# A change to a kernel

A Trainium2 kernel in Tile. Each change is traced through the code before it is run; then its result is given, and at the end why.

## The inputs

From the reference program:

~~~python
kernel_name = 'mk_adaln_d1_jaxref_r4_884b7f'
~~~

The reference program's inputs, by name, type and shape:

~~~text
L0_attn_x: float32 [2, 1024, 512]
L0_attn_Wq: float32 [512, 2048]
L0_attn_Wk: float32 [512, 512]
L0_attn_Wv: float32 [512, 512]
L0_attn_Wo: float32 [2048, 512]
L0_ffn_w_gate_up: float32 [4096, 512]
L0_ffn_w_proj: float32 [512, 2048]
L0_c: float32 [2, 512]
L0_wmod: float32 [512, 3072]
~~~

## The kernel

This version passes the check below. Parts that the changes do not touch are left out, as marked.

~~~python
from contextlib import ExitStack
import concourse.bass as bass
import concourse.tile as tile
from concourse import mybir
from concourse.masks import make_identity
from concourse._compat import with_exitstack
F32 = mybir.dt.float32
F32R = mybir.dt.float32r
BF = mybir.dt.bfloat16
AF = mybir.ActivationFunctionType
ALU = mybir.AluOpType
AX = mybir.AxisListType
PSUM = bass.MemoryType.PSUM
DRAM = bass.MemoryType.DRAM
B, S, E = 2, 1024, 512
H, KVH, D = 32, 8, 64
G = H // KVH
HID = 2048
NT = B * S
EC = E // 128
FC = HID // 128
NEG = -3.0e38
F32_EPS = 1.1920928955078125e-07
class InOrder:
    def __init__(self, tc, eng, on):
        self.tc, self.eng, self.on = tc, eng, on
    def __getattr__(self, name):
        f = getattr(self.eng, name)
        def call(*a, **k):
            ins = f(*a, **k)
            return self.tc.keep_in_program_order(ins) if self.on else ins
        return call
@with_exitstack
def block_kernel(ctx, tc, x, wq, wk, wv, wo, wgu, wpj, cin, wmod, cos, sin, out):
# ... lines 35 to 40 stand in the diff
    dram = ctx.enter_context(tc.tile_pool(name="dram", bufs=1, space=DRAM))
    ps = ctx.enter_context(tc.tile_pool(name="ps", bufs=1, space=PSUM))
    def stile(name):
        return ps.tile([128, 512], F32, name=name, tag="s", bufs=3)
    def xtile(shape, name):
        return ps.tile(shape, F32, name=name, tag="x", bufs=4)
    def otile(name):
        return ps.tile([128, 512], F32, name=name, tag="o", bufs=1)
    ident = const.tile([128, 128], F32, name="ident")
    make_identity(nc, ident)
    cmask = const.tile([128, 512], F32, name="cmask")
    P.memset(cmask, 0.0)
    P.affine_select(out=cmask[:, 384:512], in_=cmask[:, 384:512], pattern=[[-1, 128]],
                    compare_op=ALU.is_ge, fill=NEG, base=0, channel_multiplier=1)
    ones = const.tile([128, 64], F32, name="ones")
    P.memset(ones, 1.0)
    gones = const.tile([128, 128], BF, name="gones")
    P.memset(gones, 0.0)
    P.memset(gones[0:64, 0:64], 1.0)
    P.memset(gones[64:128, 64:128], 1.0)
    mhalf = const.tile([128, 4], F32, name="mhalf")
    P.memset(mhalf, -0.5)
    modT = const.tile([128, 4, EC, B], F32, name="modT")
    sc = const.tile([128, EC, B], F32, name="sc")
# ... lines 65 to 242 stand in the diff
            def value():
                V.tensor_tensor(st["s"], st["s"], st["a"], ALU.add)
# ... lines 245 to 251 stand in the diff
            return load, cast, scale, pick, diff, value, masked, signed, store
        qwork = []
        for n in range(4):
            for k in range(EC):
                for o in range(2):
                    qwork.append((wgu[k * 128:(k + 1) * 128, o * HID + n * 512:o * HID + n * 512 + 512],
                                  gus[n][:, :, k, o, :].rearrange("f p c -> p f c")))
        qwork += [(wpj[k * 128:(k + 1) * 128, :], pjs[k][:, :]) for k in range(FC)]
        units = [(b, g, i) for b in range(B) for g in range(KVH) for i in range(NI)]
        st_k, st_v, st_w, st_u = {}, {}, {}, {}
        def load_unit(u):
            b, g, i = units[u]
            if (b, g) not in st_k:
                k1 = kp.tile([128, S], F32R, name="k1")
                k2 = kp.tile([65, S], F32R, name="k2")
                kk = f32(ks[b][g // 4][:, g % 4, :])
                for c in range(2):
                    SY.dma_start(f32(k1[c * 64:c * 64 + 64, :]), kk[0:64])
                SY.dma_start(f32(k2[0:64, :]), kk[64:128])
                P.memset(f32(k2[64:65, :]), 1.0)
                st_k[(b, g)] = (k1, k2)
                if g % 2 == 0:
                    vt = kp.tile([128, S // 128, 128], F32, name="vt")
                    SY.dma_start(vt, vs[b * S:(b + 1) * S, g * 64:g * 64 + 128].rearrange("(t p) n -> p t n", p=128))
                    st_v[(b, g // 2)] = vt
            t1 = qp.tile([128, 4, 256], F32R, name="t1")
            t2 = qp.tile([65, 4, 256], F32R, name="t2")
            qq = f32(qs[b][g][:, :, i * 256:(i + 1) * 256])
            SY.dma_start(f32(t1), qq)
# ... lines 281 to 287 stand in the diff
            ws = st_w[(b, g)] if c == 0 else st_w[(b, g)][2]
            if c == 0:
                woH = wp.tile([128, 2, E], F32R, name="woH")
                woL = wp.tile([128, 2, E], F32R, name="woL")
                st_w[(b, g)] = (woH, woL, ws)
            woH, woL = st_w[(b, g)][:2]
            split(ws[:, c, :], woH[:, c, :], woL[:, c, :])
# ... lines 295 to 301 stand in the diff
            pm = xtile([128, 512], "pm")
            T.matmul(pm[:, :w], t1[:, h, s * 128:(s + 1) * 128], k1[:, lo * 128:hi * 128], start=True, stop=True)
# ... lines 304 to 323 stand in the diff
            b, g, i = units[u]
            k1, k2 = st_k[(b, g)][:2]
            t1, t2 = st_u[u]["t1"], st_u[u]["t2"]
            q0 = 128 if j == 2 * i + 1 else 0
            kk = slice(j * 128, (j + 1) * 128)
            p = stile("ps_").rearrange("p (b q) -> p b q", q=256)
            hs = slice(hp_ * 2, hp_ * 2 + 2)
            T.matmul(p[:, :, q0:], k1[:, kk], t1[:, hs, q0:], start=True, stop=False)
            T.matmul(p[:, :, q0:], k2[:, kk], t2[:, hs, q0:], start=False, stop=True)
            if hp_ == 0:
                st_u[u][j] = pp.tile([128, 4, 256], F32, name="e", tag="e", bufs=5)
            e = st_u[u][j]
            A.activation(e[:, hs, q0:], p[:, :, q0:], AF.Exp, scale=0.125)
            if j >= 2 * i and hp_ == 1:
                P.affine_select(out=e[:, :, q0:q0 + 128], in_=e[:, :, q0:q0 + 128], pattern=[[0, 4], [1, 128]],
                                compare_op=ALU.is_ge, fill=0.0, base=0, channel_multiplier=-1)
        def av(u, j):
            b, g, i = units[u]
            d = st_u[u]
            e = d.pop(j)
# ... lines 344 to 350 stand in the diff
                T.matmul(d["po"][hp_ * 64:hp_ * 64 + 64, :, q0:], vv, e[:, hp_ * 2:hp_ * 2 + 2, q0:], start=(j == 0), stop=(j == last))
            acc = d["acc"]
            if j == last:
                d["on"] = tp.tile([128, 512], F32, name="on", bufs=4)
                A.activation(d["on"].rearrange("p (a q) -> p a q", q=256), d["po"], AF.Copy)
            if j == 0:
                d["e0"] = e
                return
            prev = d["e0"] if j == 1 else acc
            if j == 1 and last == 1:
                A.activation(acc[:, :, 0:128], prev[:, :, 0:128], AF.Copy)
            P.tensor_tensor(acc[:, 0:3, q0:], prev[:, 0:3, q0:], e[:, 0:3, q0:], ALU.add)
            return lambda: V.tensor_tensor(acc[:, 3, q0:], prev[:, 3, q0:], e[:, 3, q0:], ALU.add)
        def row_sums(u):
            d = st_u[u]
            pr = xtile([128, 512], "pr")
# ... lines 367 to 380 left out
            V.tensor_tensor(d["on"], d["on"], d["ri"], ALU.mult)
# ... lines 382 to 389 left out
        def project(u, s, part):
# ... lines 391 to 394 left out
                st_u[u]["pj"] = xtile([128, 512], "pj")
            pj = st_u[u]["pj"]
            terms = [(o_, w_, c) for o_, w_ in ((oH, woH), (oL, woH), (oH, woL)) for c in range(2)]
            for n in range(part * 3, part * 3 + 3):
                o_, w_, c = terms[n]
# ... lines 400 to 402 left out
            acc = oacc[b * 8 + 2 * i + s]
# ... lines 404 to 408 left out
        def residual(u):
            b, g, i = units[u]
            tt = b * 8 + 2 * i
            d = st_u[u]
            def load():
                d["xr"] = gp.tile([128, 2, E], F32, name="xr", bufs=2)
                SY.dma_start(d["xr"], x[tt * 128:(tt + 2) * 128, :].rearrange("(t p) e -> p t e", p=128))
            def gate(s):
                V.tensor_tensor(oacc[tt + s], oacc[tt + s], ga[:, b, :], ALU.mult)
            def add(s):
                V.tensor_tensor(oacc[tt + s], oacc[tt + s], d["xr"][:, s, :], ALU.add)
            def stats(s):
                if s == 0:
                    d["st"] = gp.tile([128, 2, 6], F32, name="st")
                    d["mv"] = gp.tile([128, 2, 2], F32, name="mv")
                V.bn_stats(d["st"][:, s, :], oacc[tt + s])
                V.bn_aggr(d["mv"][:, s, :], d["st"][:, s, :])
            def rstd():
                ve = gp.tile([128, 2], F32, name="ve")
                V.tensor_scalar(ve, d["mv"][:, :, 1], 1e-5, None, ALU.add)
                d["rs"] = gp.tile([128, 2], F32, name="rs")
                P.tensor_tensor(d["rs"], ve, mhalf[:, 0:2], ALU.pow)
            def norm(s):
                V.tensor_scalar(d["xr"][:, s, :], oacc[tt + s], d["mv"][:, s, 0:1], d["rs"][:, s:s + 1],
                                ALU.subtract, ALU.mult)
            c = [("n", load, 0)]
            for s in range(2):
                c += [("v", lambda s=s, f=f: f(s), 0.25) for f in (gate, add, stats)]
            c += [("v", rstd, 1), ("v", lambda: norm(0), 0.25), ("v", lambda: norm(1), 0.75)]
            return c
        def second_T(u, e):
            b, g, i = units[u]
            d = st_u[u]
# ... lines 442 to 451 stand in the diff
            seq += [(u, j) for j in range(2 * units[u][2] + 2)]
        LA = 2
        AHEAD = 3
        MD = 4
        work = []
        for u in range(len(units)):
            i = units[u][2]
            for s in range(2):
                n = 2 * i + s + 1
                chunks = [(0, n)] if n <= 4 else [(0, n // 2), (n // 2, n)]
                for h in range(4):
                    for c, (lo, hi) in enumerate(chunks):
                        work.append((u, (hi - lo) * 133 + 100, lambda a=(u, h, s, c, lo, hi): max_chunk(*a)))
            work.append((u, 70, lambda u=u: max_join(u)))
            work.append((u, 0, lambda u=u: max_end(u)))
# ... lines 467 to 472 left out
        def reload(cur):
            nonlocal loaded
            while loaded < len(units) and loaded <= cur + AHEAD:
                load_unit(loaded)
                loaded += 1
        def advance(step, cur):
            nonlocal credit
            rate, cum = 0, 0
            for n, (u, c, f) in enumerate(work):
                if u > cur + AHEAD:
                    break
                cum += c
                if n + 1 == len(work) or work[n + 1][0] != u:
                    rate = max(rate, cum / max(1, start[u] - 2 - step))
            credit = min(credit, 0) + rate / 3
            while work and credit > 0 and work[0][0] <= cur + AHEAD:
                u, c, f = work.pop(0)
# ... lines 490 to 497 stand in the diff
        def other(step):
            used = set()
            for q in sorted((q for q in queue if q[0] <= step), key=lambda q: q[0]):
                kind, f, gap = q[1][0]
                if kind not in used:
                    queue.remove(q)
                    f()
                    if len(q[1]) > 1:
                        chain(step + gap, q[1][1:])
                    if kind != "n":
# ... lines 508 to 516 stand in the diff
                reload(cur)
                if j == 0 and units[u][2] == 1:
                    load_wo(*units[u][:2])
                    chain(s + 5, [("v", lambda k=units[u][:2], c=c: split_wo(*k, c), 1) for c in range(2)])
                while u not in ended:
                    work.pop(0)[2]()
                scores(u, j, 0)
                advance(s, cur)
                other(s)
                scores(u, j, 1)
                advance(s, cur)
            other(s + 0.25)
            if LA <= s < len(seq) + LA:
                u, j = seq[s - LA]
                f = av(u, j)
                if f:
                    chain(s + 1, [("v", f, 0)])
                if j == 2 * units[u][2] + 1:
                    c = [("p", lambda u=u: row_sums(u), 2.25), ("v", lambda u=u: invert(u), 3),
                         ("v", lambda u=u: normalize(u), 1), ("n", lambda u=u: high(u), 1), ("v", lambda u=u: low(u), 1)]
# ... lines 537 to 637 stand in the diff
    import concourse.bacc as bacc
    from concourse.bass_utils import run_bass_kernel_spmd
    c_ = np.ascontiguousarray
    half = D // 2
    inv = (np.float32(1.0) / np.float32(10000.0) ** (np.arange(half, dtype=np.float32) / np.float32(half))).astype(np.float32)
    ang = np.arange(S, dtype=np.float32)[None, :] * np.tile(inv, 4)[:, None]
    vals = {
        "x": c_(np.asarray(L0_attn_x).reshape(NT, E)),
        "wq": c_(np.asarray(L0_attn_Wq).reshape(E, KVH, G, 2, half).transpose(0, 1, 3, 2, 4).reshape(E, H * D)),
        "wk": c_(np.asarray(L0_attn_Wk).reshape(E, 2, 4, 2, half).transpose(0, 1, 3, 2, 4).reshape(E, KVH * D)),
        "wv": c_(np.asarray(L0_attn_Wv)),
        "wo": c_(np.asarray(L0_attn_Wo).reshape(KVH, 2, 2, D, E).transpose(0, 2, 1, 3, 4).reshape(H * D, E)),
        "wgu": c_(np.asarray(L0_ffn_w_gate_up).T),
        "wpj": c_(np.asarray(L0_ffn_w_proj).T),
        "cin": c_(np.asarray(L0_c).T),
        "wmod": c_(np.asarray(L0_wmod)),
# ... lines 654 to 658 left out
    for name in _NAMES:
        a = vals[name]
        arrays[f"in_{name}"] = a
        args.append(nc.dram_tensor(f"in_{name}", a.shape, mybir.dt.from_np(a.dtype), kind="ExternalInput").ap())
    args.append(nc.dram_tensor("out_0", (NT, E), F32, kind="ExternalOutput").ap())
# ... lines 664 to 667 left out
~~~

## The check

Each version is built for the chip and then run in the instruction-level simulator with its race detector on. The run must end, and the outputs must be finite and agree with the reference within bounds. A version can fail by a data race, a semaphore race, a deadlock, NaN or inf, wrong values, a read of memory that it has not written, or a refusal by the build. The simulator fills memory that was never written with NaN and refuses most reads of bytes that still belong to an earlier tile. Tile gives a tile its slot at its first write; tiles of one tag take their slots in the order in which the code first writes them, while other ready work may be reordered; a deadlock over slots is found when the kernel is built. The race detector takes semaphore waits and drains, with what follows from them, as order. Queue order serves between TensorE's matmuls and transposes, except in the row-tile case below; on another engine it does not order a compute instruction's write after an earlier compute instruction's read, whatever the distance. It also counts as data races, when nothing orders them, two engines on one PSUM bank and 32-partition quadrant, reads included; two matmuls from different row tiles of one tiling mode into one bank and quadrant; and two Pool instructions in which different Q7 cores both read or both write the same 16 partitions, the cores being counted from each operand's start partition. A wait on an engine's compute instruction covers its earlier compute instructions. Most reads of SBUF or PSUM bytes last written under another tensor's name are refused, padding included.

## Change 1, to the kernel above

~~~diff
--- before.py
+++ after.py
@@ -35,6 +35,8 @@
     nc = tc.nc
     T = InOrder(tc, nc.tensor, True)
     V, A, P, SY = (InOrder(tc, e, False) for e in (nc.vector, nc.scalar, nc.gpsimd, nc.sync))
+    for e in (V, A, P, SY):
+        e.on = True
     def f32(ap):
         return ap.bitcast(F32)
     const = ctx.enter_context(tc.tile_pool(name="const", bufs=1, reuse_waits="tile"))
@@ -65,178 +67,267 @@
     qs = [[dram.tile([128, 4, S], F32R, name=f"qs{b}_{g}") for g in range(KVH)] for b in range(B)]
     ks = [[dram.tile([128, 4, S], F32R, name=f"ks{b}_{i}") for i in range(2)] for b in range(B)]
     vs = dram.tile([NT, KVH * D], F32, name="vs")
+    gates = [dram.tile([B, E], F32, name=f"gate{i}") for i in range(2)]
     gus = [dram.tile([4, 128, EC, 2, 128], F32R, name=f"gus{n}") for n in range(4)]
     pjs = [dram.tile([128, E], F32R, name=f"pjs{f}") for f in range(FC)]
     h2s = [dram.tile([2, 128, EC, 512], F32R, name=f"h2s{i}") for i in range(NT // 512)]
-    def norm_rows(xts, pool, xn):
-        n = len(xts)
-        st = pool.tile([128, n, 6], F32, name="st")
-        mv = pool.tile([128, n, 2], F32, name="mv")
-        for t in range(n):
-            V.bn_stats(st[:, t, :], xts[t])
-            V.bn_aggr(mv[:, t, :], st[:, t, :])
-        ve = pool.tile([128, n], F32, name="ve")
-        V.tensor_scalar(ve, mv[:, :, 1], 1e-5, None, ALU.add)
-        rs = pool.tile([128, n], F32, name="rs")
-        P.tensor_tensor(rs, ve, mhalf[:, 0:n], ALU.pow)
-        for t in range(n):
-            V.tensor_scalar(xn[:, t, :], xts[t], mv[:, t, 0:1], rs[:, t:t + 1], ALU.subtract, ALU.mult)
-    def modulate_T(b, xn, n, pool, si, hH, hL, e):
+    def transpose_x(xn, n, e):
         pt = xtile([128, n * 128], "pt")
         for t in range(n):
             T.transpose(pt[:, t * 128:(t + 1) * 128], xn[:, t, e * 128:(e + 1) * 128], ident)
-        h = pool.tile([128, n * 128], F32, name="h")
+        return pt
+    def modulate(b, pt, pool, si, hH, hL, e, eng):
+        h = pool.tile([128, pt.shape[1]], F32, name="h", bufs=2)
         V.tensor_scalar(h, pt, modT[:, si + 1, e, b:b + 1], modT[:, si, e, b:b + 1], ALU.mult, ALU.add)
         A.activation(hH[:, e, :], h, AF.Copy)
-        P.tensor_tensor(hL[:, e, :], h, f32(hH[:, e, :]), ALU.subtract)
-    def gate_rows(pool, dst, base):
-        for n in range(2):
-            nn = slice(n * 256, (n + 1) * 256)
-            wm = pool.tile([128, EC, 256], F32, name="wmg", tag="h2H")
-            SY.dma_start(wm, wmod[:, base + n * 256:base + n * 256 + 256].rearrange("(k p) n -> p k n", p=128))
-            for b in range(B):
-                pg = xtile([128, 256], "pg")
-                for k in range(EC):
-                    T.matmul(pg, sc[:, k, b:b + 1].broadcast_to([128, 128]), wm[:, k, :],
-                             start=(k == 0), stop=(k == EC - 1))
-                sg = pool.tile([128, 256], F32, name="sg")
-                V.tensor_scalar(sg, pg, 0.0, 2.0, ALU.is_ge, ALU.mult)
-                mg = pool.tile([128, 256], F32, name="mg")
-                A.activation(mg, pg, AF.Abs)
-                V.tensor_scalar(mg, mg, 0.25, None, ALU.max)
-                V.scalar_tensor_tensor(dst[:, b, nn], sg, -1.0, mg, ALU.add, ALU.mult)
+        eng.tensor_tensor(hL[:, e, :], h, f32(hH[:, e, :]), ALU.subtract)
+    def gate(i, pool, tag):
+        base = (2, 5)[i] * E
+        d = {}
+        def load():
+            d["w"] = [pool.tile([128, 2, E], F32, name="wmg", tag=tag, bufs=2) for _ in range(2)]
+            for n in range(2):
+                SY.dma_start(d["w"][n], wmod[n * 256:(n + 1) * 256, base:base + E].rearrange("(k p) n -> p k n", p=128))
+        def product():
+            pg = xtile([128, E], "pg")[0:B]
+            for k in range(EC):
+                T.matmul(pg, sc[:, k, :], d["w"][k // 2][:, k % 2, :], start=(k == 0), stop=(k == EC - 1))
+            sg, mg = d["w"][0][0:B, 0, :], d["w"][0][0:B, 1, :]
+            A.activation(mg, pg, AF.Abs)
+            V.tensor_scalar(sg, pg, 0.0, 2.0, ALU.is_ge, ALU.mult)
+        def floor():
+            mg = d["w"][0][0:B, 1, :]
+            V.tensor_scalar(mg, mg, 0.25, None, ALU.max)
+        def sign():
+            sg, mg = d["w"][0][0:B, 0, :], d["w"][0][0:B, 1, :]
+            V.scalar_tensor_tensor(sg, sg, -1.0, mg, ALU.add, ALU.mult)
+        def spread(dst):
+            SY.dma_start(gates[i][:, :], d["w"][0][0:B, 0, :])
+            SY.dma_start(dst, gates[i].rearrange("(o b) e -> o b e", o=1).broadcast_to([128, B, E]))
+        return load, product, floor, sign, spread
     def split(src, hi, lo):
         A.activation(hi, src, AF.Copy)
         V.tensor_tensor(lo, src, f32(hi), ALU.subtract)
-    with tc.tile_pool(name="wA", bufs=1, reuse_waits="tile") as wp, tc.tile_pool(name="xA", bufs=1, reuse_waits="tile") as xp, \
-            tc.tile_pool(name="hA", bufs=2, reuse_waits="tile") as hp, tc.tile_pool(name="tA", bufs=2, reuse_waits="tile") as tp:
-        ct = tp.tile([128, EC, B], F32, name="ct", bufs=1)
-        SY.dma_start(ct, cin.rearrange("(k p) b -> p k b", p=128))
-        A.activation(sc, ct, AF.Silu)
-        xts0 = xp.tile([128, 4, E], F32, name="xt", tag="xt")
-        SY.dma_start(xts0, x[0:512, :].rearrange("(t p) e -> p t e", p=128))
-        cs = wp.tile([128, S], F32, name="cs")
-        sn = wp.tile([128, S], F32, name="sn")
-        def mods(i):
-            src = (0, 1, 3, 4)[i]
-            pm = xtile([128, EC, B], "pm")
-            for e in range(EC):
-                if e % 2 == 0:
-                    wm = tp.tile([128, EC, 256], F32, name="wm", tag="stage")
-                    c0 = src * E + e * 128
-                    SY.dma_start(wm, wmod[:, c0:c0 + 256].rearrange("(k p) n -> p k n", p=128))
+    def pool(stack, name, bufs=1, **kw):
+        return stack.enter_context(tc.tile_pool(name=name, bufs=bufs, reuse_waits="tile", **kw))
+    left, right = ExitStack(), ExitStack()
+    lp, hp0 = pool(left, "lA"), pool(left, "h0A")
+    rp, hp1, tp = pool(right, "wA", side="right"), pool(right, "h1A", side="right"), pool(right, "tA", 2, side="right")
+    wH, wL = {}, {}
+    for n, p in (("wk", lp), ("wv", lp), ("wq", rp)):
+        width = 2048 if n == "wq" else 512
+        wH[n] = p.tile([128, EC, width], F32R, name=n + "H")
+        wL[n] = p.tile([128, EC, width], F32R, name=n + "L")
+    cs = rp.tile([128, S], F32, name="cs")
+    sn = rp.tile([128, S], F32, name="sn")
+    ct = lp.tile([128, EC, B], F32, name="ct")
+    SY.dma_start(ct, cin.rearrange("(k p) b -> p k b", p=128))
+    A.activation(sc, ct, AF.Silu)
+    def load_x(blk):
+        xt = lp.tile([128, 4, E], F32, name="xt")
+        for t in range(4):
+            SY.dma_start(xt[:, t, :], x[blk * 512 + t * 128:blk * 512 + t * 128 + 128, :])
+        st_x[blk] = dict(x=xt)
+    st_x = {}
+    staged = []
+    sources = [wmod[:, src * E + n * 256:src * E + n * 256 + 256] for src in (0, 1) for n in range(2)]
+    sources += [wq[:, n * 256:n * 256 + 256] for n in range(wq.shape[1] // 256)]
+    sources += [wmod[:, src * E + n * 256:src * E + n * 256 + 256] for src in (3, 4) for n in range(2)]
+    def stage():
+        if sources:
+            st = lp.tile([128, EC, 256], F32, name="stage", bufs=4)
+            SY.dma_start(st, sources.pop(0).rearrange("(k p) n -> p k n", p=128))
+            staged.append(st)
+    def mods(i):
+        pm = stile("pm")[:, 0:EC * B].rearrange("p (e b) -> p e b", b=B)
+        for n in range(2):
+            wm = staged.pop(0)
+            for e in (2 * n, 2 * n + 1):
                 for k in range(EC):
                     T.matmul(pm[:, e, :], wm[:, k, e % 2 * 128:e % 2 * 128 + 128], sc[:, k, :],
                              start=(k == 0), stop=(k == EC - 1))
-            if i % 2:
-                V.tensor_scalar(modT[:, i], pm, 1.0, None, ALU.add)
-            else:
-                V.tensor_copy(modT[:, i], pm)
-        mods(0)
-        mods(1)
-        wkH = wp.tile([128, EC, 512], F32R, name="wkH")
-        wkL = wp.tile([128, EC, 512], F32R, name="wkL")
-        wvH = wp.tile([128, EC, 512], F32R, name="wvH")
-        wvL = wp.tile([128, EC, 512], F32R, name="wvL")
-        wqH = wp.tile([128, EC, 2048], F32R, name="wqH")
-        wqL = wp.tile([128, EC, 2048], F32R, name="wqL")
-        SY.dma_start(cs, cos)
-        SY.dma_start(sn, sin)
-        def load_w(src, hi, lo):
-            for n in range(src.shape[1] // 256):
-                nn = slice(n * 256, (n + 1) * 256)
-                st = tp.tile([128, EC, 256], F32, name="st_w", tag="stage")
-                SY.dma_start(st, src[:, nn].rearrange("(k p) n -> p k n", p=128))
-                split(st, hi[:, :, nn], lo[:, :, nn])
-        load_w(wk, wkH, wkL)
-        load_w(wv, wvH, wvL)
-        load_w(wq, wqH, wqL)
-        mods(2)
-        mods(3)
-        def rope(hH, hL, wH, wL, c0, tok, dst):
-            pt = []
-            for half in range(2):
-                p = xtile([128, 512], "pqk") if half else stile("pqk")
-                pt.append(p)
-                cc = slice(c0 + half * 128, c0 + half * 128 + 128)
-                n = 0
-                for w_, h_ in ((wH, hH), (wH, hL), (wL, hH)):
-                    for k in range(EC):
-                        T.matmul(p, w_[:, k, cc], h_[:, k, :], start=(n == 0), stop=(n == 11))
-                        n += 1
-            c_, s_ = cs[:, tok:tok + 512], sn[:, tok:tok + 512]
-            a = tp.tile([128, 512], F32, name="ra")
-            bb = tp.tile([128, 512], F32, name="rb")
-            c = tp.tile([128, 512], F32, name="rc")
-            d = tp.tile([128, 512], F32, name="rd")
-            V.tensor_tensor(a, pt[0], c_, ALU.mult)
-            V.tensor_tensor(c, pt[0], s_, ALU.mult)
-            V.tensor_tensor(bb, pt[1], s_, ALU.mult)
-            V.tensor_tensor(d, pt[1], c_, ALU.mult)
-            P.tensor_tensor(a, a, bb, ALU.subtract)
-            P.tensor_tensor(c, c, d, ALU.add)
+            stage()
+        if i % 2:
+            V.tensor_scalar(modT[:, i], pm, 1.0, None, ALU.add)
+        else:
+            V.tensor_copy(modT[:, i], pm)
+    def load_w(name, src, i):
+        w = hp1.tile([128, EC, 512], F32R, name=("hH", "hL")[i])
+        first[name] = f32(w)
+        for n in range(2):
+            SY.dma_start(f32(w[:, :, n * 256:n * 256 + 256]), src[:, n * 256:n * 256 + 256].rearrange("(k p) n -> p k n", p=128))
+    first = {}
+    def split_w(name, n):
+        nn = slice(n * 256, n * 256 + 256)
+        if name == "wq":
+            st = staged.pop(0)
+        else:
+            st = first[name][:, :, nn]
+        split(st, wH[name][:, :, nn], wL[name][:, :, nn])
+        if name == "wq":
+            stage()
+    def stats(blk, t):
+        d = st_x[blk]
+        if t == 0:
+            d["st"] = lp.tile([128, 4, 6], F32, name="st", bufs=2)
+            d["mv"] = lp.tile([128, 4, 2], F32, name="mv", bufs=2)
+        V.bn_stats(d["st"][:, t, :], d["x"][:, t, :])
+        V.bn_aggr(d["mv"][:, t, :], d["st"][:, t, :])
+    def rstd(blk):
+        d = st_x[blk]
+        ve = lp.tile([128, 4], F32, name="ve")
+        V.tensor_scalar(ve, d["mv"][:, :, 1], 1e-5, None, ALU.add)
+        d["rs"] = lp.tile([128, 4], F32, name="rs", bufs=2)
+        P.tensor_tensor(d["rs"], ve, mhalf, ALU.pow)
+    def norm(blk, t):
+        d = st_x[blk]
+        V.tensor_scalar(d["x"][:, t, :], d["x"][:, t, :], d["mv"][:, t, 0:1], d["rs"][:, t:t + 1], ALU.subtract, ALU.mult)
+    def first_T(blk, e):
+        d = st_x[blk]
+        if e == 0:
+            d["h"] = [(hp0, hp1)[blk % 2].tile([128, EC, 512], F32R, name=n) for n in ("hH", "hL")]
+        d["pt"] = d.get("pt", {})
+        d["pt"][e] = transpose_x(d["x"], 4, e)
+    def first_h(blk, e):
+        d = st_x[blk]
+        modulate(blk // 2, d["pt"].pop(e), lp, 0, *d["h"], e, V if blk == 0 and e % 2 else P)
+    ropes = []
+    def rope_mm(blk, name, c0, dst, between=None):
+        hH, hL = st_x[blk]["h"]
+        pt = []
+        for half in range(2):
+            if half and between:
+                between()
+            p = xtile([128, 512], "pqk") if half else stile("pqk")
+            pt.append(p)
+            cc = slice(c0 + half * 128, c0 + half * 128 + 128)
+            n = 0
+            for w_, h_ in ((wH[name], hH), (wH[name], hL), (wL[name], hH)):
+                for k in range(EC):
+                    T.matmul(p, w_[:, k, cc], h_[:, k, :], start=(n == 0), stop=(n == 11))
+                    n += 1
+        ropes.append([pt, blk % 2 * 512, dst])
+    def rope_mul():
+        pt, tok, dst = ropes[-1]
+        c_, s_ = cs[:, tok:tok + 512], sn[:, tok:tok + 512]
+        a, bb, c, d = (tp.tile([128, 512], F32, name=n) for n in ("ra", "rb", "rc", "rd"))
+        V.tensor_tensor(a, pt[0], c_, ALU.mult)
+        V.tensor_tensor(c, pt[0], s_, ALU.mult)
+        V.tensor_tensor(bb, pt[1], s_, ALU.mult)
+        V.tensor_tensor(d, pt[1], c_, ALU.mult)
+        P.tensor_tensor(a, a, bb, ALU.subtract)
+        P.tensor_tensor(c, c, d, ALU.add)
+        ropes[-1][0] = (a, c)
+    def rope_end(n):
+        while len(ropes) > n:
+            (a, c), tok, dst = ropes.pop(0)
             rr = tp.tile([128, 4, 512], F32R, name="rr")
             for i, r in enumerate((a, c)):
                 A.activation(rr[:, i, :], r, AF.Copy)
                 V.tensor_tensor(rr[:, 2 + i, :], r, f32(rr[:, i, :]), ALU.subtract)
             for h in range(4):
                 SY.dma_start(f32(dst[:, h, tok:tok + 512]).rearrange("(c d) t -> d c t", c=4), f32(rr[h * 32:h * 32 + 32]))
-        for blk in range(NT // 512):
-            b, tok = blk // 2, (blk % 2) * 512
+    def value(blk, t):
+        hH, hL = st_x[blk]["h"]
+        p = xtile([128, 512], "pv")
+        tt = slice(t * 128, t * 128 + 128)
+        n = 0
+        for w_, h_ in ((wH["wv"], hH), (wH["wv"], hL), (wL["wv"], hH)):
+            for k in range(EC):
+                T.matmul(p, h_[:, k, tt], w_[:, k, :], start=(n == 0), stop=(n == 11))
+                n += 1
+        vt = lp.tile([128, KVH * D], F32, name="vt", bufs=2)
+        A.activation(vt, p, AF.Copy)
+        SY.dma_start(vs[(blk * 4 + t) * 128:(blk * 4 + t + 1) * 128, :], vt)
+    def keys_values(blk):
+        b = blk // 2
+        if blk < 3:
+            load_x(blk + 1)
+        for i in range(2):
+            rope_mm(blk, "wk", i * 256, ks[b][i])
             if blk == 0:
-                xt = xts0
-            else:
-                xt = xp.tile([128, 4, E], F32, name="xt", tag="xt")
-                SY.dma_start(xt, x[blk * 512:(blk + 1) * 512, :].rearrange("(t p) e -> p t e", p=128))
-            hH = hp.tile([128, EC, 512], F32R, name="hH")
-            hL = hp.tile([128, EC, 512], F32R, name="hL")
-            norm_rows([xt[:, t, :] for t in range(4)], tp, xt)
-            for e in range(EC):
-                modulate_T(b, xt, 4, tp, 0, hH, hL, e)
-            for i in range(2):
-                rope(hH, hL, wkH, wkL, i * 256, tok, ks[b][i])
-            for t in range(4):
-                p = xtile([128, 512], "pv")
-                tt = slice(t * 128, t * 128 + 128)
-                n = 0
-                for w_, h_ in ((wvH, hH), (wvH, hL), (wvL, hH)):
-                    for k in range(EC):
-                        T.matmul(p, h_[:, k, tt], w_[:, k, :], start=(n == 0), stop=(n == 11))
-                        n += 1
-                vt = tp.tile([128, KVH * D], F32, name="vt")
-                A.activation(vt, p, AF.Copy)
-                SY.dma_start(vs[(blk * 4 + t) * 128:(blk * 4 + t + 1) * 128, :], vt)
+                split_w("wv", i)
+            rope_mul()
+            rope_end(1)
+        if blk == 1:
+            mods(2)
+            mods(3)
+        for t in range(4):
+            value(blk, t)
+            if blk == 0:
+                split_w("wq", t)
+            if t == 0:
+                rope_end(0)
+            if blk < 3:
+                stats(blk + 1, t)
+        if blk < 3:
+            rstd(blk + 1)
+    def queries(blk, g, between=None):
+        rope_mm(blk, "wq", g * 256, qs[blk // 2][g], between)
+        nxt = blk < 3 and 2 <= g < 6
+        if nxt:
+            first_T(blk + 1, g - 2)
+        if blk == 0 and g < 4:
+            split_w("wq", g + 4)
+        rope_mul()
+        if nxt:
+            first_h(blk + 1, g - 2)
+        if blk < 3 and g < 2:
+            norm(blk + 1, 2 * g)
+            norm(blk + 1, 2 * g + 1)
+        rope_end(1)
+    stage()
+    stage()
+    load_x(0)
+    load_w("wk", wk, 0)
+    stage()
+    stage()
+    SY.dma_start(cs, cos)
+    SY.dma_start(sn, sin)
+    load_w("wv", wv, 1)
+    mods(0)
+    for t in range(4):
+        stats(0, t)
+    rstd(0)
+    for t in range(4):
+        norm(0, t)
+    split_w("wk", 0)
+    split_w("wk", 1)
+    for e in range(EC):
+        first_T(0, e)
+    mods(1)
+    for e in range(EC):
+        first_h(0, e)
+    for blk in range(NT // 512):
+        keys_values(blk)
+        if blk < NT // 512 - 1:
             for g in range(KVH):
-                rope(hH, hL, wqH, wqL, g * 256, tok, qs[b][g])
-    late = ctx.enter_context(tc.tile_pool(name="late", bufs=1, reuse_waits="tile"))
-    oacc = [late.tile([128, E], F32, name=f"oacc{t}") for t in range(NT // 128)]
+                queries(blk, g)
+    left.close()
+    left, rightB, outer = ExitStack(), ExitStack(), ExitStack()
     NI = S // 256
     linv = [dram.tile([2, 512], F32, name=f"linv{u}") for u in range(B * KVH * NI)]
-    with tc.tile_pool(name="kB", bufs=2, reuse_waits="tile") as kp, tc.tile_pool(name="qB", bufs=4, reuse_waits="tile") as qp, \
-            tc.tile_pool(name="pB", bufs=1, reuse_waits="tile") as pp, tc.tile_pool(name="tB", bufs=2, reuse_waits="tile") as tp, \
-            tc.tile_pool(name="wB", bufs=2, reuse_waits="tile") as wp, tc.tile_pool(name="gB", bufs=1, reuse_waits="tile") as gp:
-        ga = gp.tile([128, B, E], F32, name="ga")
-        for e in (V, A, P, SY):
-            e.on = True
+    qp, kp, sp, pp = pool(left, "qB", 4), pool(left, "kB", 2), pool(left, "sB", 2), pool(left, "eB", 5)
+    if True:
         def quant(src, dst):
             st = {}
             def load():
-                st["w"] = gp.tile([128, 512], F32, name="w32")
+                st["w"] = up.tile([128, 512], F32, name="w32")
                 SY.dma_start(st["w"], src)
             def cast():
-                w = gp.tile([128, 512], BF, name="wbf")
+                w = up.tile([128, 512], BF, name="wbf")
                 A.activation(w, st["w"], AF.Copy)
-                st["a"] = gp.tile([128, 512], BF, name="wabs")
+                st["a"] = up.tile([128, 512], BF, name="wabs")
                 A.activation(st["a"], w, AF.Abs)
-                st["sg"] = gp.tile([128, 512], BF, name="wsg")
+                st["sg"] = up.tile([128, 512], BF, name="wsg")
                 A.activation(st["sg"], w, AF.Sign)
             def scale():
                 st["pq"] = xtile([128, 512], "pq")
                 T.matmul(st["pq"], gones, st["a"], start=True, stop=True)
-                st["s"] = gp.tile([128, 512], BF, name="ws")
+                st["s"] = up.tile([128, 512], BF, name="ws")
                 V.tensor_scalar(st["s"], st["pq"], 1.0 / 64, 1e-8, ALU.mult, ALU.max)
             def pick():
-                st["m"] = gp.tile([128, 512], BF, name="wm_")
+                st["m"] = up.tile([128, 512], BF, name="wm_")
                 V.scalar_tensor_tensor(st["m"], st["s"], 257.0 / 512, st["a"], ALU.mult, ALU.is_lt)
             def diff():
                 V.tensor_tensor(st["s"], st["s"], st["a"], ALU.subtract)
@@ -245,7 +336,7 @@
             def masked():
                 V.tensor_tensor(st["s"], st["s"], st["m"], ALU.mult)
             def signed():
-                st["r"] = gp.tile([128, 512], F32R, name="wr")
+                st["r"] = up.tile([128, 512], F32R, name="wr")
                 P.tensor_tensor(st["r"], st["s"], st["sg"], ALU.mult)
             def store():
                 SY.dma_start(f32(dst), f32(st["r"]).rearrange("p (f c) -> p f c", c=128) if len(dst.shape) == 3 else f32(st["r"]))
@@ -281,7 +372,7 @@
             SY.dma_start(f32(t2[0:64]), qq[0:64])
             st_u[u] = dict(t1=t1, t2=t2)
         def load_wo(b, g):
-            ws = wp.tile([128, 2, E], F32, name="wos", bufs=1)
+            ws = up.tile([128, 2, E], F32, name="wos")
             SY.dma_start(ws, wo[g * 256:(g + 1) * 256, :].rearrange("(c p) n -> p c n", p=128))
             st_w[(b, g)] = ws
         def split_wo(b, g, c):
@@ -295,7 +386,7 @@
         def max_chunk(u, h, s, c, lo, hi):
             k1 = st_k[units[u][:2]][0]
             if "mx" not in st_u[u]:
-                st_u[u]["mx"] = tp.tile([128, 8, 2], F32, name="mx", bufs=3)
+                st_u[u]["mx"] = sp.tile([128, 8, 2], F32, name="mx", bufs=3)
                 P.memset(st_u[u]["mx"], NEG)
             t1, mx = st_u[u]["t1"], st_u[u]["mx"]
             w = (hi - lo) * 128
@@ -304,20 +395,20 @@
             dst = mx[:, h * 2 + s, c:c + 1]
             with tc.high_priority(300):
                 if hi == 2 * units[u][2] + s + 1:
-                    junk = tp.tile([128, 512], BF, name="junk")
+                    junk = sp.tile([128, 512], BF, name="junk")
                     V.tensor_tensor_reduce(junk[:, :w], pm[:, :w], cmask[:, 512 - w:], 1.0, NEG, ALU.add, ALU.max, dst)
                 else:
                     V.tensor_reduce(dst, pm[:, :w], AX.X, ALU.max)
         def max_join(u):
             mx = st_u[u]["mx"]
-            st_u[u]["mm"] = tp.tile([128, 8], F32, name="mm")
+            st_u[u]["mm"] = sp.tile([128, 8], F32, name="mm")
             V.tensor_tensor(st_u[u]["mm"], mx[:, :, 0], mx[:, :, 1], ALU.max)
         def max_end(u):
             t2 = st_u[u]["t2"]
             ended.add(u)
             pm = xtile([8, 128], "pmT")
             T.transpose(pm, st_u[u]["mm"], ident)
-            mt = tp.tile([8, 128], F32R, name="mt")
+            mt = sp.tile([8, 128], F32R, name="mt")
             A.activation(mt, pm, AF.Copy, scale=-1.0)
             A.dma_start(f32(t2[64:65, :, :]).rearrange("p h (s q) -> p (h s) q", s=2), f32(mt))
         def scores(u, j, hp_):
@@ -344,7 +435,7 @@
             last = 2 * i + 1
             if j == 0:
                 d["po"] = otile("po").rearrange("p (a q) -> p a q", q=256)
-                d["acc"] = pp.tile([128, 4, 256], F32, name="acc", bufs=3)
+                d["acc"] = gp.tile([128, 4, 256], F32, name="acc", bufs=3)
             q0 = 128 if j == last else 0
             vv = st_v[(b, g // 2)][:, j, g % 2 * 64:g % 2 * 64 + 64]
             for hp_ in range(2):
@@ -442,10 +533,11 @@
             if e == 0:
                 d["h"] = [gp.tile([128, EC, 256], F32R, name=n) for n in ("h2H", "h2L")]
             hH, hL = d["h"]
-            modulate_T(b, d["xr"], 2, gp, 2, hH, hL, e)
-            if e == EC - 1:
-                for n, h_ in enumerate((hH, hL)):
-                    SY.dma_start(f32(h2s[b * 2 + i // 2][n, :, :, i % 2 * 256:i % 2 * 256 + 256]), f32(h_))
+            modulate(b, transpose_x(d["xr"], 2, e), gp, 2, hH, hL, e, P)
+        def store(u):
+            b, g, i = units[u]
+            for n, h_ in enumerate(st_u[u]["h"]):
+                SY.dma_start(f32(h2s[b * 2 + i // 2][n, :, :, i % 2 * 256:i % 2 * 256 + 256]), f32(h_))
         seq, start = [], {}
         for u in range(len(units)):
             start[u] = len(seq)
@@ -490,8 +582,17 @@
                 f()
                 credit -= c
         reload(0)
+        for g in range(KVH):
+            queries(NT // 512 - 1, g, lambda: [work.pop(0)[2]() for n in range(2)] if g else None)
+        rope_end(0)
         while 0 not in ended:
             work.pop(0)[2]()
+        right.close()
+        late = pool(ctx, "late", side="right")
+        tp, wp, gp = pool(rightB, "tB", 2, side="right"), pool(rightB, "wB", 2, side="right"), pool(rightB, "gB", side="right")
+        up = pool(outer, "uB", side="right")
+        oacc = [late.tile([128, E], F32, name=f"oacc{t}") for t in range(NT // 128)]
+        ga = gp.tile([128, B, E], F32, name="ga")
         queue = []
         def chain(step, items):
             queue.append((step, items))
@@ -508,9 +609,10 @@
                         used.add(kind)
         for n, w in enumerate(qwork):
             chain(6 * n, list(zip("nnpvvvvnn", quant(*w), (2.5, 1.5, 0.25, 0.25, 0.25, 0.25, 0.25, 1.5, 0))))
-        chain(4, [("p", lambda: gate_rows(gp, ga, 2 * E), 0)])
+        gl = gate(0, gp, "xr")
+        chain(4, list(zip("npvvn", gl[:4] + (lambda: gl[4](ga),), (4, 1, 1, 2, 0))))
         s = 0
-        while s < len(seq) + LA or queue:
+        while s < len(seq) + LA:
             cur = seq[s][0] if s < len(seq) else len(units)
             if s < len(seq):
                 u, j = seq[s]
@@ -537,101 +639,145 @@
                     c += [("p", lambda u=u, k=k: project(u, k // 2, k % 2), 0.25) for k in range(4)]
                     if units[u][1] == KVH - 1:
                         c += residual(u)
-                        c += [("p", lambda u=u, e=e: second_T(u, e), 0.25) for e in range(EC)]
+                        c += [("p", lambda u=u, e=e: second_T(u, e), 0.25 if e < EC - 1 else 4) for e in range(EC)]
+                        c += [("n", lambda u=u: store(u), 0)]
                     chain(s + 2.25, c)
             other(s + 0.5)
             if s < len(seq):
                 advance(s, cur)
             other(s + 0.75)
             s += 1
-        for e in (V, A, P, SY):
-            e.on = False
-    with tc.tile_pool(name="wC", bufs=1, reuse_waits="tile") as wp, tc.tile_pool(name="hC", bufs=2, reuse_waits="tile") as hp, \
-            tc.tile_pool(name="tC", bufs=2, reuse_waits="tile") as tp, tc.tile_pool(name="mC", bufs=2, reuse_waits="tile") as mp:
-        gu_sb = [wp.tile([128, EC, 2, 128], F32R, name=f"gu{f}") for f in range(FC)]
-        pj_sb = [wp.tile([128, E], F32R, name=f"pj{f}") for f in range(FC)]
-        gb = wp.tile([128, B, E], F32, name="gb")
-        NBLK = NT // 512
-        st = {}
-        def load_h(blk):
-            h_ = [hp.tile([128, EC, 512], F32R, name=f"h2_{n}") for n in range(2)]
+    outer.close()
+    left.close()
+    cp = pool(ctx, "cC")
+    gu_sb, pj_sb = {}, {}
+    NBLK = NT // 512
+    st = {}
+    gb = {}
+    def load_h(blk, n):
+        d = st.setdefault(blk, dict(h={}))
+        d["h"][n] = (cp if blk % 2 == 0 else cp2).tile([128, EC, 512], F32R, name=f"h2_{n}")
+        SY.dma_start(f32(d["h"][n]), f32(h2s[blk][n]))
+    def load_gu(f):
+        gu_sb[f] = (cp if f < 8 else cp2).tile([128, EC, 2, 128], F32R, name=f"gu{f}")
+        SY.dma_start(f32(gu_sb[f]), f32(gus[f // 4][f % 4]))
+    def load_pj(f):
+        pj_sb[f] = (cp if f < 8 else cp2).tile([128, E], F32R, name=f"pj{f}")
+        SY.dma_start(f32(pj_sb[f]), f32(pjs[f][:, :]))
+    def hidden(blk, f):
+        d = st[blk]
+        pgu = []
+        for o in range(2):
+            p = stile("pgu")
+            pgu.append(p)
+            n = 0
+            for i in range(2):
+                for k in range(EC):
+                    T.matmul(p, gu_sb[f][:, k, o, :], d["h"][i][:, k, :], start=(n == 0), stop=(n == 7))
+                    n += 1
+            if o == 0:
+                drain()
+        d["pgu"] = pgu
+    def product(blk, f):
+        d = st[blk]
+        pgu = d["pgu"]
+        gs = cp.tile([128, 512], F32, name="gs", bufs=2)
+        A.activation(gs, pgu[0], AF.Silu)
+        hm = cp.tile([128, 512], F32, name="hm", bufs=2)
+        V.tensor_tensor(hm, gs, pgu[1], ALU.mult)
+        mH = cp.tile([128, 512], F32R, name="mH", bufs=2)
+        mL = cp.tile([128, 512], F32R, name="mL", bufs=2)
+        A.activation(mH, hm, AF.Copy)
+        V.tensor_tensor(mL, hm, f32(mH), ALU.subtract)
+        if f == 0:
+            d["sq"] = cp.tile([128, 512], F32, name="sq", bufs=2)
+            P.tensor_tensor(d["sq"], hm, hm, ALU.mult)
+        else:
+            s2 = cp.tile([128, 512], F32, name="s2", bufs=2)
+            P.tensor_tensor(s2, hm, hm, ALU.mult)
+            P.tensor_tensor(d["sq"], d["sq"], s2, ALU.add)
+        d[f] = (mH, mL)
+    def proj(blk, f):
+        d = st[blk]
+        if f == 0:
+            d["po"] = [otile("pfo")] + [xtile([128, 512], "pfo") for _ in range(3)]
+        m_ = d.pop(f)
+        for t in range(4):
             for n in range(2):
-                SY.dma_start(f32(h_[n]), f32(h2s[blk][n]))
-            st[blk] = dict(h=h_)
-        def hidden(blk, f):
-            d = st[blk]
-            pgu = []
-            for o in range(2):
-                p = stile("pgu")
-                pgu.append(p)
-                n = 0
-                for h_ in d["h"]:
-                    for k in range(EC):
-                        T.matmul(p, gu_sb[f][:, k, o, :], h_[:, k, :], start=(n == 0), stop=(n == 7))
-                        n += 1
-            gs = tp.tile([128, 512], F32, name="gs")
-            A.activation(gs, pgu[0], AF.Silu)
-            hm = tp.tile([128, 512], F32, name="hm")
-            V.tensor_tensor(hm, gs, pgu[1], ALU.mult)
-            mH = mp.tile([128, 512], F32R, name="mH")
-            mL = mp.tile([128, 512], F32R, name="mL")
-            A.activation(mH, hm, AF.Copy)
-            V.tensor_tensor(mL, hm, f32(mH), ALU.subtract)
-            if f == 0:
-                d["sq"] = tp.tile([128, 512], F32, name="sq")
-                P.tensor_tensor(d["sq"], hm, hm, ALU.mult)
-            else:
-                s2 = tp.tile([128, 512], F32, name="s2")
-                P.tensor_tensor(s2, hm, hm, ALU.mult)
-                P.tensor_tensor(d["sq"], d["sq"], s2, ALU.add)
-            d[f] = (mH, mL)
-        def proj(blk, f):
-            d = st[blk]
-            if f == 0:
-                d["po"] = [otile("pfo")] + [xtile([128, 512], "pfo") for _ in range(3)]
-            m_ = d.pop(f)
-            for t in range(4):
-                for n in range(2):
-                    T.matmul(d["po"][t], m_[n][:, t * 128:(t + 1) * 128], pj_sb[f], start=(f == 0 and n == 0),
-                             stop=(f == FC - 1 and n == 1))
-        def finish(blk):
-            d = st[blk]
-            b = blk // 2
-            ys = []
-            for t in range(4):
-                y = tp.tile([128, E], F32, name=f"y{t}", bufs=1)
-                A.activation(y, d["po"][t], AF.Copy)
+                T.matmul(d["po"][t], m_[n][:, t * 128:(t + 1) * 128], pj_sb[f], start=(f == 0 and n == 0),
+                         stop=(f == FC - 1 and n == 1))
+    def finish(blk):
+        d = st[blk]
+        b = blk // 2
+        ys = []
+        for t in range(4):
+            if t % 2 == 0:
+                y = cp.tile([128, 2, E], F32, name="y", bufs=2)
                 ys.append(y)
-            pm = xtile([128, 4], "pms")
-            for t in range(4):
-                T.matmul(pm[:, t:t + 1], d["sq"][:, t * 128:(t + 1) * 128], ones[:, 0:1], start=True, stop=True)
-            ve = tp.tile([128, 4], F32, name="ve2")
-            V.tensor_scalar(ve, pm, 1.0 / HID, F32_EPS, ALU.mult, ALU.add)
-            rs = tp.tile([128, 4], F32, name="rs2")
-            P.tensor_tensor(rs, ve, mhalf, ALU.pow)
-            for t in range(4):
-                V.scalar_tensor_tensor(ys[t], ys[t], rs[:, t:t + 1], gb[:, b, :], ALU.mult, ALU.mult)
-                V.tensor_tensor(ys[t], ys[t], oacc[blk * 4 + t], ALU.add)
-                tt = blk * 4 + t
-                SY.dma_start(out[tt * 128:(tt + 1) * 128, :], ys[t])
-        load_h(0)
-        seq = [(blk, f) for blk in range(NBLK) for f in range(FC)]
-        for s in range(len(seq) + 2):
-            if s < len(seq):
-                blk, f = seq[s]
-                if blk == 0:
-                    SY.dma_start(f32(gu_sb[f]), f32(gus[f // 4][f % 4]))
-                    SY.dma_start(f32(pj_sb[f]), f32(pjs[f][:, :]))
-                hidden(blk, f)
-                if f == 2 and blk + 1 < NBLK:
-                    load_h(blk + 1)
-                if s == 0:
-                    gate_rows(wp, gb, 5 * E)
-            if s >= 2:
-                blk, f = seq[s - 2]
-                proj(blk, f)
-                if f == FC - 1:
-                    finish(blk)
+            A.activation(y[:, t % 2, :], d["po"][t], AF.Copy)
+        pm = xtile([128, 4], "pms")
+        for t in range(4):
+            T.matmul(pm[:, t:t + 1], d["sq"][:, t * 128:(t + 1) * 128], ones[:, 0:1], start=True, stop=True)
+        ve = cp.tile([128, 4], F32, name="ve2")
+        V.tensor_scalar(ve, pm, 1.0 / HID, F32_EPS, ALU.mult, ALU.add)
+        rs = cp.tile([128, 4], F32, name="rs2")
+        P.tensor_tensor(rs, ve, mhalf, ALU.pow)
+        for t in range(4):
+            y = ys[t // 2][:, t % 2, :]
+            V.scalar_tensor_tensor(y, y, rs[:, t:t + 1], gb["t"][:, b, :], ALU.mult, ALU.mult)
+            V.tensor_tensor(y, y, oacc[blk * 4 + t], ALU.add)
+            if t % 2 == 1:
+                tt = blk * 4 + t - 1
+                SY.dma_start(out[tt * 128:(tt + 2) * 128, :].rearrange("(t p) e -> p t e", p=128), ys[t // 2])
+    vs_ = s
+    def drain():
+        nonlocal vs_
+        for _ in range(2):
+            other(vs_)
+            vs_ += 0.4
+    load_h(0, 0)
+    load_gu(0)
+    cp.tile([128, 512], F32, name="gs", bufs=2)
+    load_h(0, 1)
+    for f in range(1, 3):
+        load_gu(f)
+    for f in range(3):
+        load_pj(f)
+    seqC = [(blk, f) for blk in range(NBLK) for f in range(FC)]
+    for s in range(len(seqC) + 2):
+        if s < len(seqC):
+            blk, f = seqC[s]
+            if s == 7:
+                while queue:
+                    drain()
+                rightB.close()
+                cp2 = pool(ctx, "cC2")
+                for e in (V, A, P, SY):
+                    e.on = False
+                gl = gate(1, cp, "y")
+                gb["t"] = cp2.tile([128, B, E], F32, name="gb")
+                for f_ in gl[:4]:
+                    f_()
+                gl[4](gb["t"])
+            if blk == 0 and f + 3 < FC and s not in (5, 6):
+                for f_ in ((8, 9, 10) if s == 7 else (f + 3,)):
+                    load_gu(f_)
+                    load_pj(f_)
+            hidden(blk, f)
+        drain()
+        if s >= 2:
+            blk, f = seqC[s - 2]
+            proj(blk, f)
+            if f == FC - 1:
+                finish(blk)
+        if s < len(seqC):
+            blk, f = seqC[s]
+            product(blk, f)
+        drain()
+        if s < len(seqC):
+            if f == 8 and blk + 1 < NBLK:
+                load_h(blk + 1, 0)
+                load_h(blk + 1, 1)
 _NAMES = ["x", "wq", "wk", "wv", "wo", "wgu", "wpj", "cin", "wmod", "cos", "sin"]
 def kernel(L0_attn_x, L0_attn_Wq, L0_attn_Wk, L0_attn_Wv, L0_attn_Wo, L0_ffn_w_gate_up, L0_ffn_w_proj, L0_c, L0_wmod):
     import numpy as np
~~~

### Trace

1. The hunks, in diff order.
 - All four wrappers get `on = True` from the start; T was already ordered.
 - New DRAM `gates`; phase A becomes explicit stages (`stage`, `mods`, `split_w`, `first_T`, `rope_*`) on pools `lp`, `hp0` (left) and `rp`, `hp1`, `tp` (right).
 - quant tiles and `wos` move to `up`; max tiles move to `sp`; `acc` moves to `gp`.
 - `second_T` loses its store, which becomes a queue item.
 - Block 3's queries interleave with early max work.
 - The main loop no longer waits for `queue`; `drain()` empties it inside phase C until `s == 7`.
 - Phase C uses `cp`, then `cp2`; `proj` takes one `o` slot and three `x` slots.

2. Do the four `stage` slots run out under the fixed order? Four wmod pieces are staged first. `mods(0)` and `mods(1)` each pop two and stage two, leaving wq0..3. `keys_values(0)` splits wq0..3 and stages wq4..7; `queries(0, 0..3)` splits wq4..7 and stages the last four wmod pieces, which `mods(2)` and `mods(3)` pop. Column block g is split before `queries(0, g)` reads it. Closed.

3. Rope slots: `rope_end(1)` follows every `rope_mul`, so at most two `ra`/`rc` are live in two slots. `first_T(0, 0..3)` takes all four `x` slots; `mods(1)` uses `stile`, and `first_h` frees them. `wk` and `wv` raw data sit in hp1's hH/hL and are read by `split_w` before block 1's h is written. Closed.

4. Phase A space, in bytes. lp: 32768 weights, 8192 xt, 16384 stage, 4096 h, 4096 vt, about 384 small = 65920. hp0 16384. rp 73728, hp1 16384, tp 32768. const 3264. Sum 208448, below about 208 KiB. The main total, and the C total while `rightB` is open, depend on `tB` tiles in omitted lines and cannot be formed.

5. Is `up` used after `outer.close()`? There are 48 quant chains starting at 6n, the last at 282; `seq` has 16 × 20 = 320 entries and the loop ends at s = 322. The last `split_wo` is due at 307 and 308. Closed. One lambda that reads `e` (pool `pp`) is due at 322, after `left.close()`. The bytes of `e` start at about 60.6 KB of the left side, above what `cp` writes before that lambda runs in the first drain. How the builder treats the late access is not shown, so nothing rests on it.

6. PSUM in phase C. `x` has `bufs=4`. At `f == 0`, `proj` runs `[otile("pfo")] + [xtile([128, 512], "pfo") for _ in range(3)]`, first written at s = 2 and held until `finish(0)` at s = 17. Queue items drained meanwhile have one `x` slot. `project` takes `st_u[u]["pj"] = xtile(...)` and spreads its six terms over two parts (`range(part * 3, part * 3 + 3)`), so its slot spans two queue items. Can another `x` user fall between those parts after s = 2? The tail must be run by hand.

7. Clock: `vs_` starts at 322 and rises 0.4 per `other`. Each s makes six calls (two in `hidden`, two before `proj`, two after `product`), call k at 322 + 0.4k. `proj(0, 0)` follows k15. Each call runs at most one "p" and one "v", earliest due first, ties in queue order.

8. Units 61, 62, 63 end their av at s = 307, 313, 321, so their chains start at 309.25, 315.25, 323.25. Unit 61's row sums, invert, normalize and low run at 309.25, 311.5, 314.5 and 316.5; projects 317.5–318.25; load 318.5; gate0 318.75. Lambdas of unit 63 take the V turn at 319 and 320.25, so add0 is 319.25, stats0 319.5, gate1 319.75, add1 320.5. Unit 62's invert ran at 317.5, so normalize (due 320.5) takes 320.75. stats1 is 321.25, the lambda 321.5, rstd 321.75; unit 62's `high` is also 321.75.

9. Drain: k0 is the last lambda. norm0 of 61 and low of 62 are both due 322.75; rstd was processed first, so norm0 is k2, low k3, norm1 k4. Unit 63's `row_sums` is k4. Unit 62's project (due 324.2) and 61's `second_T` (324.35) alternate: k6 project, k7 T0, then on to k12 project and k13 T3. This interleaving precedes the three `pfo` slots, so four slots suffice there.

10. Unit 62: load k13, gate0 k14, add0 k15, stats0 k16, gate1 k17. Unit 63: invert k10 (326.0), normalize due 329.0 at k18. Back to 62: add1 k19, stats1 k20, rstd k21 (due 330.25). Unit 63's `high` (due 330.2) also runs at k21, ahead of rstd, so at k24 `low` of 63 precedes norm0 of 62, both due 331.4. norm0 is k25 and norm1 k26 (332.4), making T0 due 333.15. Unit 63's first project part is due 332.6.

11. The "p" turns: k27 (332.8) project s=0 part 0. k28 (333.2): part 1 due 333.05 against T0 333.15, so part 1, and that pj can close. k29 (333.6): T0. k30 (334.0): project s=1 part 0 (due 333.45) before T1 (333.85). k31 (334.4): T1 (333.85) before project s=1 part 1 (334.25). So `second_T(62, 1)` is emitted between the two parts of unit 63's second `pj`. That is at s = 5, before the `while queue` at s = 7.

12. Slots at k31: three `pfo` of block 0, one `pj` holding three of its six terms, and `pt` of T1 wanting a fifth. A `pfo` slot frees only in `finish(0)`, after matmuls at s = 17. The `pj` slot frees only after part 1, which is emitted after T1. `T = InOrder(tc, nc.tensor, True)` fixes TensorE order, so part 1 cannot overtake T1. T1's first write waits for a slot that only later TensorE work releases: a cycle. Could the other PSUM tags help? `s` and `o` are separate tags, so no.

13. Remaining places. `gu` and `pj` loads 3..7 come at s = 0..4, and 8, 9, 10 at s = 7 after `cp2` opens. `gate(1)` would use the last `x` slot after the queue is empty. Neither brings an earlier fault.

14. Weighing: the slot cycle follows from emission order and `bufs=4`, independent of timing. The due-time margins at k28–k31 are 0.05 or more, beyond float noise. The late read of `e` is only a possibility. The forecast is a deadlock over the `x` slots, found when the kernel is built.

Verdict before the run: it deadlocks (chance of passing: 20 in 100).

### Result

The version deadlocked.

~~~text
DeadlockException: Deadlock detected!
Tile h2_0_15491 (needed by I-15492, InstDMACopy from kernel.py::30) is waiting for a slot of tag 'h2_0' (without tag= or offset=, a tile's tag is its name) of pool 'cC' (bufs=1); all of that tag's slots are held by h2_0_14269.
Tile h2_1_15493 (needed by I-15494, InstDMACopy from kernel.py::30) is waiting for a slot of tag 'h2_1' (without tag= or offset=, a tile's tag is its name) of pool 'cC' (bufs=1); all of that tag's slots are held by h2_1_14274.
Tile pt_14597 (needed by I-14598, InstMatmult from kernel.py::30) is waiting for a slot of tag 'x' of pool 'ps' (bufs=4); all of that tag's slots are held by pfo_14442, pfo_14443, pfo_14444, pj_14593.
If the tiles on a line above must be live at the same time, raise bufs= for their tag or give some of them another tag.
  line 810, in kernel: with tile.TileContext(nc) as tc:
~~~

## Trying a fix

Steps 11 and 12 found it: pt_14597 is the `second_T` transpose wanting a fifth `x` slot, while pfo_14442 to pfo_14444 and pj_14593 hold four. The h2 lines follow from the stalled matmuls. A two-block `pt` needs a slot outside `x`; `s` supplies it.

~~~diff
--- before.py
+++ after.py
@@ -73,5 +73,5 @@
     h2s = [dram.tile([2, 128, EC, 512], F32R, name=f"h2s{i}") for i in range(NT // 512)]
     def transpose_x(xn, n, e):
-        pt = xtile([128, n * 128], "pt")
+        pt = xtile([128, n * 128], "pt") if n == 4 else stile("pt")[:, 0:n * 128]
         for t in range(n):
             T.transpose(pt[:, t * 128:(t + 1) * 128], xn[:, t, e * 128:(e + 1) * 128], ident)
~~~

At most two `pgu` tiles live across a drain, so the third `s` slot serves each `pt`, whose reader is emitted at once in `modulate`. The `x` tag then holds three `pfo` and one `pj`. Phase A keeps its four `x` transposes. The attention scores also free their `s` slots by earlier activations. Faults hidden behind the deadlock, such as space reuse after `left.close()` or the late read of `e`, remain the main risk. Chance of passing: 69 in 100.

The patched version passed the check.

The pass confirms that moving the two-block `pt` to tag `s` removes the wait on `x`, and that no further fault lay behind it for the check; the patched version was not run on a chip. The patch cures the fault and keeps the change. It gives up some slack in `s`: every `second_T` transpose, in attention too, now shares three slots with the scores or `pgu`.

## Why change 1 failed

A slot may be waited for only if what frees it can run before the instruction that waits. Tag `x` has `bufs=4`, and `T = InOrder(tc, nc.tensor, True)` keeps TensorE in program order, so TensorE work emitted behind the waiting transpose cannot run first and help to free a slot for it. Before the change the loop ran `while s < len(seq) + LA or queue`, so the queue was empty before any `pfo` took a slot.

On a chip. The build stops while the instructions are being ordered, so no program exists and nothing reaches a chip.

The trace in hindsight. Steps 11 and 12 decided it, and they hold: `second_T` falls between the two parts of unit 63's second `pj`, with three `pfo` held. The three ids between `pj_14593` and `pt_14597` fit the first part's three matmuls, with the transpose next as `I-14598`. The message does not name the unit or `e` of the `pt`; those rest on the clock. Step 4 left the later space totals unformed; those with `tB` open rest on left-out lines. Step 5's late read of `e` after `left.close()` stays in the patched version, which passed.

To carry over. When leftover queued work is drained into a later phase, count the slots of each PSUM tag that the later phase holds for long, and look for an item that spans two queue entries with another user of that tag between them on the in-order TensorE.
